# A change to a kernel

A Trainium2 kernel in raw Bass. Each change is traced through the code before it is run; then its result is given, and at the end why.

## The inputs

From the reference program:

~~~python
kernel_name = 'mk_seq_postln_d1_jaxref_r8_343fdb'
_drawn_inputs = setup_inputs
def setup_inputs(seed: int=0):
    np.random.seed(seed)
    _w = jnp.asarray
    def _L0_attn_setup():
        import jax, jax.numpy as jnp
        import numpy as np
        NUM_HEADS = 16
        HIDDEN = 128
        HEAD_DIM = HIDDEN // NUM_HEADS
        B, L = (2, 256)
        key = jax.random.key(seed)
        ks = jax.random.split(key, 5)
        scale = 1.0 / np.sqrt(HIDDEN)
        return {'x': jax.random.normal(ks[0], (B, L, HIDDEN), dtype=jnp.float32), 'Wq': jax.random.normal(ks[1], (HIDDEN, HIDDEN), dtype=jnp.float32) * scale, 'Wk': jax.random.normal(ks[2], (HIDDEN, HIDDEN), dtype=jnp.float32) * scale, 'Wv': jax.random.normal(ks[3], (HIDDEN, HIDDEN), dtype=jnp.float32) * scale, 'Wo': jax.random.normal(ks[4], (HIDDEN, HIDDEN), dtype=jnp.float32) * scale}
    _L0_attn_in = _L0_attn_setup()
    def _L0_ffn_setup():
        import jax, jax.numpy as jnp
        import numpy as np
        B, L, D = (2, 128, 128)
        HID, E, K = (256, 8, 2)
        key = jax.random.key(seed)
        ks = jax.random.split(key, 4)
        std = 0.02
        return {'x': jax.random.normal(ks[0], (B, L, D), dtype=jnp.float32), 'router_scale': jnp.ones((D,), dtype=jnp.float32), 'router_w': jax.random.normal(ks[1], (D, E), dtype=jnp.float32) * std, 'gating_w': jax.random.normal(ks[2], (E, 2, HID, D), dtype=jnp.float32) * std, 'linear_w': jax.random.normal(ks[3], (E, HID, D), dtype=jnp.float32) * std, 'per_expert_scale': jnp.ones((E,), dtype=jnp.float32)}
    _L0_ffn_in = _L0_ffn_setup()
    _d = {'L0_attn_x': _L0_attn_in['x'], 'L0_attn_Wq': _L0_attn_in['Wq'], 'L0_attn_Wk': _L0_attn_in['Wk'], 'L0_attn_Wv': _L0_attn_in['Wv'], 'L0_attn_Wo': _L0_attn_in['Wo'], 'L0_ffn_router_scale': _L0_ffn_in['router_scale'], 'L0_ffn_router_w': _L0_ffn_in['router_w'], 'L0_ffn_gating_w': _L0_ffn_in['gating_w'], 'L0_ffn_linear_w': _L0_ffn_in['linear_w'], 'L0_ffn_per_expert_scale': _L0_ffn_in['per_expert_scale']}
    _x0 = _d['L0_attn_x']
    _d['L0_attn_x'] = jax.random.normal(jax.random.fold_in(jax.random.key(seed), 1), (1, 2048, 128), dtype=_x0.dtype)
    del _x0
    return _d
def setup_inputs(seed=0):
    import zlib
    import numpy as np
    out = dict(_drawn_inputs(seed))
    spreads = {'L0_ffn_router_scale': (1.0, 0.6), 'L0_ffn_per_expert_scale': (1.0, 0.6)}
    factors = {'L0_attn_Wq': 3.459,
     'L0_ffn_router_w': 8.0,
     'L0_ffn_gating_w': 8.0,
     'L0_ffn_linear_w': 8.0}
    for name, (base, spread) in spreads.items():
        noise = np.random.default_rng([zlib.crc32(name.encode()), seed]).standard_normal(out[name].shape)
        drawn = base * np.exp(spread * noise) if base else spread * noise
        out[name] = jnp.asarray(drawn.astype(out[name].dtype))
    for name, factor in factors.items():
        out[name] = (out[name] * factor).astype(out[name].dtype)
    return out
~~~

## The kernel

This version passes the check below. Parts that the changes do not touch are left out, as marked.

~~~python
from contextlib import ExitStack
import concourse.bass as bass
from concourse import mybir
from concourse.alu_op_type import AluOpType as ALU
F32 = mybir.dt.float32
F32R = mybir.dt.float32r
BF16 = mybir.dt.bfloat16
I32 = mybir.dt.int32
U32 = mybir.dt.uint32
ACT = mybir.ActivationFunctionType
AX = mybir.AxisListType
P = 128
D = 128
T = 2048
CHUNKS = T // P
GROUP = 4
GROUPS = CHUNKS // GROUP
PAIR = 2
PAIRS = CHUNKS // PAIR
PE_PAIRS = (3, 5, 6, 7)
POOL_PAIRS = (1, 2, 4)
V_PAIR = PAIRS - 1
H, HD = 16, 8
HE = HD + 1
KV = H * HE * HD
HEADS = [(0, 6), (6, 12), (12, 16)]
E, K, HID = 8, 2, 256
HB = HID // P
REGION = T + P
SPARE = E * REGION
BUFS = 8
FULL = T * K // P
TILES = FULL + E - 1
ROUNDS, REST = divmod(TILES, BUFS)
NSPARE = TILES - FULL
PADS = E + NSPARE
ROW = D + 2
LN_EPS, RMS_EPS, DEN_MIN = 1e-5, 1e-6, 1e-6
BELOW = -3.0e38
CONST = {}
# ... lines 41 to 45 left out
NCONST = _at
class Steps:
    def __init__(self, eng, sem):
        self.eng, self.sem, self.base, self.n = eng, sem, 0, 0
    def start(self, base):
        self.base, self.n = base, 0
    def ready(self, last=0):
        self.eng.wait_ge(self.sem, self.base + self.n - last)
    def did(self, ins):
        ins.then_inc(self.sem, 1)
        self.n += 1
    def chain(self, ins):
        self.did(ins)
        self.ready()
def build(nc, xT, x, wqkv, wo, rw, rscale, pes, gate_w, lin_w, consts, out):
    zbuf = nc.dram_tensor("zbuf", (SPARE + NSPARE * P, ROW), F32, kind="Internal").ap()
    both = nc.dram_tensor("both", (K * T + PADS * P, D), F32, kind="Internal").ap()
    with ExitStack() as ctx:
        def sb(name, shape, dt=F32):
            return ctx.enter_context(nc.sbuf_tensor(name, shape, dt))
        def bank(name, shape):
            return ctx.enter_context(nc.psum_tensor(name, shape, F32))
        def sem(name):
            return ctx.enter_context(nc.semaphore(name))
        C = sb("C", [P, NCONST])
        def const(name):
            a, b = CONST[name]
            return C[:, a:b]
# ... lines 74 to 111 left out
        root = sb("root", [P, GROUPS, 2, GROUP])
        shift = sb("shift", [P, CHUNKS])
        R = {n: sb("r_" + n, [P, GROUP, E]) for n in ("eq1", "key1", "rest", "eq2", "key2")}
        R1 = {n: sb("r_" + n, [P, GROUP]) for n in ("m1", "k1", "m2", "k2", "gap", "dlog", "elog", "esum")}
        ind = sb("ind", [P, GROUP * E], BF16)
        stri_b = sb("stri_b", [P, P], BF16)
        ones_b = sb("ones_b", [P, P], BF16)
        ind12 = sb("ind12", [P, K, GROUP, E])
        R["ind1"], R["ind2"] = ind12[:, 0], ind12[:, 1]
        pe12 = sb("pe12", [P, K, GROUP, E])
        pe_of = sb("pe_of", [P, K, GROUP])
        w12 = sb("w12", [P, K, GROUP])
        base = sb("base", [P, E])
        pos12 = sb("pos12", [P, K, GROUP, E])
# ... lines 126 to 135 left out
        past = sb("past", [1, TILES, E])
        pskip = sb("pskip", [1, TILES, E])
        te_f = sb("te_f", [1, TILES])
        tr_f = sb("tr_f", [1, TILES])
        tr_g = sb("tr_g", [1, TILES])
        te_g = sb("te_g", [1, TILES])
        tile_e = sb("tile_e", [1, TILES], I32)
        tile_r = sb("tile_r", [1, TILES], I32)
        zin = sb("zin", [P, BUFS, ROW])
        zin_hi = sb("zin_hi", [P, 2, P], F32R)
        zin_lo = sb("zin_lo", [P, 2, P], F32R)
        gelu = sb("gelu", [P, 2, HID])
        act = sb("act", [P, 2, HID])
        actT = sb("actT", [P, 2, HB, P])
        yout = sb("yout", [P, BUFS, D])
        pl = sb("pl", [P, CHUNKS, K, D])
        s1, s2, res = pl[:, :, 0], pl[:, :, 1], pl[:, :, 0]
        fstat = sb("fstat", [P, CHUNKS, 6])
        fmv = sb("fmv", [P, CHUNKS, 2])
        fvar = sb("fvar", [P, CHUNKS])
        frs = sb("frs", [P, CHUNKS])
        fshift = sb("fshift", [P, CHUNKS])
        B = [bank(f"bank{i}", [P, 512]) for i in range(8)]
        qkv_ps = B[0]
        pre_ps = B[2:5]
        state_ps = B[5][:, 0:H * HE]
        turn_ps = B[1]
        qT_ps, oT_ps = B[1][:, 0:P], B[1][:, P:2 * P]
        inter_ps, rank_ps = B[6][:, 0:H * HE], B[6][:, 256:256 + (GROUP + 1) * E]
        y_ps, lg_ps = B[7][:, 0:D], B[7][:, 256:256 + GROUP * E]
        sum_ps = {g: B[i][:, 0:PAIR * D] for i, g in enumerate(PE_PAIRS)}
        gate_ps, zinT_ps, actT_ps, yout_ps = B[0:2], B[2:4], B[4:6], B[6:8]
        w_loaded = sem("w_loaded")
        c_loaded = sem("c_loaded")
        wr_loaded = sem("wr_loaded")
        wg_loaded = [sem(f"wg_loaded{i}") for i in range(GROUP)]
        wl_loaded = sem("wl_loaded")
        xT_loaded = [sem(f"xT_loaded{j}") for j in range(GROUP)]
        x_loaded = sem("x_loaded")
        set_up = sem("set_up")
        pool_set_up = sem("pool_set_up")
        state_zero = sem("state_zero")
        qkv_done = sem("qkv_done")
        act_in = sem("act_in")
        phi_done = sem("phi_done")
        kv_done = sem("kv_done")
        qTp_done = sem("qTp_done")
        qT_done = sem("qT_done")
        pre_done = sem("pre_done")
        pre_used = sem("pre_used")
        state_used = sem("state_used")
        inter_done = sem("inter_done")
        state_done = sem("state_done")
        inter_used = sem("inter_used")
        o_done = sem("o_done")
        oTp_done = sem("oTp_done")
        oT_done = sem("oT_done")
        y_done = sem("y_done")
        summed = sem("summed")
        den_done = sem("den_done")
        rden_done = sem("rden_done")
        y_used = sem("y_used")
        negm_done = sem("negm_done")
        ssq_done = sem("ssq_done")
# ... lines 200 to 206 left out
        lg_done = sem("lg_done")
        lgs_done = sem("lgs_done")
        dlog_done = sem("dlog_done")
        elog_done = sem("elog_done")
        ind_done = sem("ind_done")
        rank_done = sem("rank_done")
        rank_used = sem("rank_used")
        route_done = sem("route_done")
        scattered = sem("scattered")
# ... lines 216 to 249 left out
        def is_last(g):
            return isinstance(g, int) and g == GROUPS - 1
        def z_of(c):
            return rows[:, c, 0, 0:D]
        def total_of(g):
            c = slice(PAIR * g, PAIR * g + PAIR)
            return sum_ps[g].rearrange("p (c d) -> p c d", d=D) if g in PE_PAIRS else s2[:, c, :]
        def exists(g, m):
            return not isinstance(g, int) or 0 <= GROUP * g + m < CHUNKS
        def groups(eng, step, start=lambda g: None):
            for m in range(-3, 6):
                step(0, m, None)
            for g in range(1, GROUPS - 1):
                start(g)
                for m in range(2, 6):
                    step(g, m, m - 2)
            start(GROUPS - 1)
            for m in range(2, 6):
                step(GROUPS - 1, m, m - 2)
        def at(k):
            return slice(k, k + 1) if isinstance(k, int) else bass.ds(k, 1)
        def after(eng, signal, count):
            if not (isinstance(count, int) and count <= 0):
                eng.wait_ge(signal, count)
        def tiles(eng, *stages):
            def step(k, n, rounds=0):
                for lag, stage in stages:
                    if not isinstance(k, int) or 0 <= k - lag < TILES:
                        stage(k - lag, (n - lag) % BUFS, rounds + (n - lag) // BUFS)
            for k in range(REST):
                step(k, k)
            with eng.Fori(0, ROUNDS) as i:
                for b in range(BUFS):
                    step(BUFS * i + (REST + b), REST + b, i)
            for k in range(TILES, TILES + max(lag for lag, _ in stages)):
                step(k, k)
        block = ctx.enter_context(nc.Block())
        @block.sync
        def _(sp):
# ... lines 289 to 297 left out
            def load(g):
                for j in range(GROUP):
                    n = GROUP * g + j
                    sp.wait_ge(qkv_done, n - GROUP + 1)
                    sp.dma_start(xTs[:, j, :], xT[:, bass.ds(n * P, P)]).then_inc(xT_loaded[j], 16)
# ... lines 303 to 324 left out
            sp.wait_ge(padded, 16 * (E + 1))
            sp.wait_ge(scattered, 16 * (K * CHUNKS + 1))
            for b in range(BUFS):
                sp.dma_start(zin[:, b, :], zbuf[bass.ds(first_rows[b], P), :]).then_inc(zin_loaded[b], 16)
# ... lines 329 to 357 left out
        def _(pool):
# ... lines 359 to 365 left out
            def outer(g, m):
                n, s = GROUP * g + m, m % GROUP
                pool.wait_ge(phi_done, n + 1)
                after(pool, pre_done, 3 * (n - GROUP + 1))
                a = v1[:, n % (2 * GROUP), :].rearrange("p (h e) -> p h e", e=HE).unsqueeze(3).to_broadcast([P, H, HE, HD])
                b = qk[:, s, D:2 * D].rearrange("p (h d) -> p h d", d=HD).unsqueeze(2).to_broadcast([P, H, HE, HD])
                pool.tensor_tensor(kv[:, s, :].rearrange("p (h e d) -> p h e d", e=HE, d=HD), a, b,
                                   ALU.mult).then_inc(kv_done, 1)
            def roots(g):
                pool.wait_ge(vare_done, g + 1)
                pool.tensor_tensor(root[:, g], vare[:, g],
                                   const("half").rearrange("p (k c) -> p k c", k=2), ALU.pow).then_inc(root_done, 1)
            def scatter(g, part=range(GROUP)):
                pool.wait_ge(route_done, g + 1)
                for j in part:
                    for r in range(K):
                        pool.indirect_dma_start(
                            zbuf, bass.IndirectOffsetOnAxis(ap=slot[:, g, r, j:j + 1].bitcast(U32), axis=0),
                            rows[:, GROUP * g + j, r, :], None).then_inc(scattered, 16)
            def step(g, m, route):
                if route == 0:
                    if g >= 2:
                        scatter(g - 2, (0,))
                    roots(g - 1)
                if exists(g, m + 2):
                    outer(g, m + 2)
                if route == 0 and g >= 2:
                    scatter(g - 2, (1,))
                if route == 2 and g >= 2:
                    scatter(g - 2, (2, 3))
            for m in range(-2, 2):
                step(0, m, None)
            for g in range(GROUPS):
                for m in range(2, 6):
                    step(g, m, m - 2 if g else None)
            last = GROUPS - 1
            roots(last)
            scatter(last - 1)
            scatter(last)
            def place(k, b):
                pool.wait_ge(yout_done, k + 1)
                pool.sem_inc(scatter_go, 1)
                pool.indirect_dma_start(
                    both, bass.IndirectOffsetOnAxis(ap=zin[:, b, D + 1:D + 2].bitcast(U32), axis=0),
                    yout[:, b, :], None).then_inc(placed[b], 16)
            with pool.Fori(0, ROUNDS) as i:
                for b in range(BUFS):
                    place(BUFS * i + b, b)
            for k in range(BUFS * ROUNDS, TILES):
                place(k, k % BUFS)
            def power(g):
                c = slice(PAIR * g, PAIR * g + PAIR)
                pool.wait_ge(fvar_done, g + 1)
                pool.tensor_tensor(frs[:, c], fvar[:, c], const("half")[:, 0:PAIR], ALU.pow).then_inc(frs_done, 1)
            def add(g):
                c = slice(PAIR * g, PAIR * g + PAIR)
                pool.wait_ge(pl_loaded[g], 16)
                pool.tensor_tensor(s1[:, c, :], pl[:, c, 0, :], pl[:, c, 1, :], ALU.add).then_inc(s1_done, 1)
            for g in range(PAIRS + 2):
                if g in POOL_PAIRS:
                    add(g)
                if g >= 2:
                    power(g - 2)
        @block.tensor
        def _(pe):
            def project(g, m):
                n = GROUP * g + m
                pe.wait_ge(xT_loaded[m % GROUP], 16 * (g + m // GROUP + 1))
                after(pe, act_in, 3 * n)
                pe.matmul(qkv_ps[:, 0:3 * D], xTs[:, m % GROUP, :], w_qkv[:, :], start=True, stop=True)\
                  .then_inc(qkv_done, 1)
            def prefix(g, m):
                n, s = GROUP * g + m, m % GROUP
                pe.wait_ge(phi_done, n + 1)
                after(pe, oT_done, n - 1)
                pe.transpose(qT_ps, qk[:, s, 0:D], const("ident")).then_inc(qTp_done, 1)
                pe.wait_ge(kv_done, n + 1)
                for b, (h0, h1) in enumerate(HEADS):
                    after(pe, pre_used, 3 * (n - 1) + b + 1 if not isinstance(g, int) or n else 0)
                    c0, c1 = h0 * HE * HD, h1 * HE * HD
                    pe.matmul(pre_ps[b][:, 0:c1 - c0], const("tri"), kv[:, s, c0:c1], start=True, stop=True)\
                      .then_inc(pre_done, 1)
            def state(g, m):
                n, s = GROUP * g + m, m % GROUP
                pe.wait_ge(state_used, n + 1)
                pe.matmul(state_ps, qk[:, s, D:2 * D], v1[:, n % (2 * GROUP), :], start=False, stop=False,
                          skip_group_check=True).then_inc(state_done, 1)
                pe.wait_ge(qT_done, n + 1)
                after(pe, o_done, n)
                pe.matmul(inter_ps, qT[:, m % 2, :], state_m[:, m % 2, :], start=True, stop=True)\
                  .then_inc(inter_done, 1)
            def turn_o(g, m):
                n = GROUP * g + m
                pe.wait_ge(o_done, n + 1)
                pe.wait_ge(qT_done, n + 2 if exists(g, m + 1) else CHUNKS)
                pe.transpose(oT_ps, o[:, m % 2, :], const("ident")).then_inc(oTp_done, 1)
            def put_out(g, m):
                n = GROUP * g + m
                after(pe, y_used, n)
                pe.matmul(y_ps, const("ident"), xs[:, at(n), :].rearrange("p c d -> p (c d)"),
                          start=True, stop=False)
                pe.wait_ge(oT_done, n + 1)
                pe.matmul(y_ps, oT[:, m % 2, :], w_o[:, :], start=False, stop=True).then_inc(y_done, 1)
            def turn_z(g):
                pe.wait_ge(z_done, GROUP * g + GROUP)
                for i in range(GROUP):
                    t = pe.transpose(turn_ps[:, i * P:(i + 1) * P], z_of(GROUP * g + i), const("ident"))
                t.then_inc(zTp_done, 1)
            def logits(g):
                pe.wait_ge(zT_done, g + 1)
                for i in range(GROUP):
                    t = pe.matmul(lg_ps[:, E * i:E * i + E], zT[:, i, :], w_r[:, :], start=True, stop=True)
                t.then_inc(lg_done, 1)
            def turn_last_z():
                pe.wait_ge(z_done, CHUNKS - GROUP // 2)
                for i in range(GROUP // 2):
                    t = pe.transpose(turn_ps[:, i * P:(i + 1) * P], z_of(CHUNKS - GROUP + i), const("ident"))
                t.then_inc(zTp_done, 1)
                pe.wait_ge(v_z_done, GROUP // 2)
                pe.wait_ge(act_in, 3 * CHUNKS)
                for i in range(GROUP // 2, GROUP):
                    t = pe.transpose(qkv_ps[:, i * P:(i + 1) * P], z_of(CHUNKS - GROUP + i), const("ident"))
                t.then_inc(zTp_done, 1)
            def last_logits():
                for i in range(GROUP):
                    if i % (GROUP // 2) == 0:
                        pe.wait_ge(zT_done, GROUPS + i // (GROUP // 2))
                    t = pe.matmul(lg_ps[:, E * i:E * i + E], zT[:, i, :], w_r[:, :], start=True, stop=True)
                t.then_inc(lg_done, 1)
            def ranks(g):
                pe.wait_ge(ind_done, g + 1)
                if g:
                    pe.wait_ge(rank_used, g)
                pe.matmul(rank_ps, const("ones")[0:1, :],
                          base[0:1, :].unsqueeze(1).to_broadcast([1, GROUP + 1, E]), start=True, stop=False)
                n = GROUP * E
                pe.matmul(rank_ps[:, 0:n], stri_b[:, :], ind[:, :], start=False, stop=False)
                for by in range(1, GROUP + 1):
                    mm = pe.matmul(rank_ps[:, by * E:], ones_b[:, :], ind[:, 0:n + E - by * E], start=False,
                                   stop=by == GROUP)
                mm.then_inc(rank_done, 1)
            def clear_state():
                pe.wait_ge(c_loaded, 16)
                pe.wait_ge(set_up, 1)
                pe.matmul(state_ps, zero[:, 0:P], zero[:, :], start=True, stop=False, skip_group_check=True)\
                  .then_inc(state_zero, 1)
            pe.wait_ge(w_loaded, 16)
            def step(g, m, route):
                if route == 2:
                    if exists(g, m - 1):
                        prefix(g, m - 1)
                    if exists(g, m + 3):
                        project(g, m + 3)
                    pe.wait_ge(qT_done, GROUP * g + m if exists(g, m - 1) else CHUNKS)
                    turn_z(g - 1)
                    if exists(g, m - 1):
                        state(g, m - 1)
                    pe.wait_ge(y_used, GROUP * g + m - 2 if exists(g, m - 3) else CHUNKS)
                    logits(g - 1)
                    if exists(g, m - 2):
                        turn_o(g, m - 2)
                        pe.wait_ge(lgs_done, g)
                        put_out(g, m - 2)
                    return
                first = isinstance(g, int) and g == 0 and m == 1
                if exists(g, m + 3) and not first:
                    project(g, m + 3)
                if isinstance(g, int) and g == 0 and m == -1:
                    clear_state()
                if exists(g, m - 1):
                    prefix(g, m - 1)
                if first:
                    project(g, m + 3)
                if exists(g, m - 2):
                    turn_o(g, m - 2)
                if route == 3 and exists(g, m - 1):
                    pe.wait_ge(o_done, GROUP * g + m - 1)
                    ranks(g - 1)
                    pe.wait_ge(rank_used, g)
                if exists(g, m - 1):
                    state(g, m - 1)
                if exists(g, m - 2):
                    if isinstance(g, int) and g == 0 and m == 2:
                        pe.wait_ge(set_up, 5)
                        pe.wait_ge(wr_loaded, 32)
                        pe.wait_ge(x_loaded, 16)
                    put_out(g, m - 2)
                if route == 3 and not exists(g, m - 1):
                    ranks(g - 1)
            groups(pe, step)
            last = GROUPS - 1
            turn_last_z()
            last_logits()
            ranks(last)
            expert = [pe.alloc_register(f"expert{b}") for b in range(4)]
            def look_up(k, b):
                pe.reg_load(expert[b % 4], tile_e[0:1, at(k)])
            def expert_of(b):
                return pe.snap(expert[b % 4], min_val=0, max_val=E - 1)
            def turn_in(k, b, rnd):
                pe.wait_ge(zin_loaded[b], 16 * (rnd + 1))
                pe.transpose(zinT_ps[b % 2][:, 0:P], zin[:, b, 0:D], const("ident")).then_inc(zinTp_done, 1)
            def gates(k, b, rnd):
                e = expert_of(b)
                hi, lo = w_hi[:, bass.ds(e, 1), :], w_lo[:, bass.ds(e, 1), :]
                hi, lo = (w.rearrange("p e h -> p (e h)") for w in (hi, lo))
                pe.wait_ge(zin_lo_done, k + 1)
                g = gate_ps[b % 2][:, :]
                pe.matmul(g, zin_hi[:, b % 2, :], hi, start=True, stop=False)
                pe.matmul(g, zin_hi[:, b % 2, :], lo, start=False, stop=False)
                pe.matmul(g, zin_lo[:, b % 2, :], hi, start=False, stop=True).then_inc(gate_done, 1)
                if not isinstance(k, int) or k + 1 < TILES:
                    look_up(k + 1, b + 1)
            def output(k, b, rnd):
                e = expert_of(b)
                pe.wait_ge(actT_done, k + 1)
                for h in range(HB):
                    mm = pe.matmul(yout_ps[b % 2][:, 0:D], actT[:, b % 2, h, :],
                                   w_l[:, bass.ds(e * (HB * D) + h * D, D)], start=(h == 0), stop=(h == HB - 1))
                mm.then_inc(yp_done, 1)
            def turn_act(k, b, rnd):
                pe.wait_ge(act_done, k + 1)
                for h in range(HB):
                    mm = pe.transpose(actT_ps[b % 2][:, h * P:(h + 1) * P], act[:, b % 2, h * P:(h + 1) * P],
                                      const("ident"))
                mm.then_inc(actTp_done, 1)
# ... lines 592 to 608 left out
        def _(ac):
            def inputs(g, m):
                n = GROUP * g + m
                ac.wait_ge(qkv_done, n + 1)
                after(ac, phi_done, n - 1)
                ac.activation(eqk[:, m % 2, :], qkv_ps[:, 0:2 * D], ACT.Exp).then_inc(act_in, 1)
                ac.activation(rqk[:, m % 2, :], qkv_ps[:, 0:2 * D], ACT.Relu).then_inc(act_in, 1)
                after(ac, state_done, n - 2 * GROUP + 1)
                after(ac, kv_done, n - 2 * GROUP + 1)
                ac.activation(v1[:, n % (2 * GROUP), :].rearrange("p (h e) -> p h e", e=HE)[:, :, 0:HD],
                              qkv_ps[:, 2 * D:3 * D].rearrange("p (h d) -> p h d", d=HD),
                              ACT.Copy).then_inc(act_in, 1)
            def copy_qT(g, m):
                n = GROUP * g + m
                ac.wait_ge(qTp_done, n + 1)
                after(ac, inter_done, n - 1)
                ac.copy(qT[:, m % 2, :], qT_ps).then_inc(qT_done, 1)
            def copy_oT(g, m):
                n = GROUP * g + m
                ac.wait_ge(oTp_done, n + 1)
                after(ac, y_done, n - 1)
                ac.copy(oT[:, m % 2, :], oT_ps).then_inc(oT_done, 1)
            def copy_y(g, m):
                n = GROUP * g + m
                ac.wait_ge(y_done, n + 1)
                after(ac, z_done, n - 2 * GROUP + 1)
                ac.activation(y[:, n % (2 * GROUP), :], y_ps, ACT.Identity,
                              accum_out=ysum[:, n:n + 1]).then_inc(y_used, 1)
            def spread(g, chunks=range(GROUP)):
                ac.wait_ge(negm_done, g + 2 if is_last(g) and GROUP - 1 in chunks else g + 1)
                for c in range(GROUP * g + chunks[0], GROUP * g + chunks[-1] + 1):
                    after(ac, ssq_done, c)
                    ac.activation(junk[:, :], y[:, c % (2 * GROUP), :], ACT.Square, bias=negm[:, c:c + 1],
                                  accum_out=ssq[:, c:c + 1]).then_inc(ssq_done, 1)
            def normalise(g, chunks=range(GROUP)):
                ac.wait_ge(shift_done, g + 1)
                ac.wait_ge(root_done, g + 1)
                for i in chunks:
                    c = GROUP * g + i
                    ac.activation(rows[:, c, :, 0:D],
                                  y[:, c % (2 * GROUP), :].unsqueeze(1).to_broadcast([P, K, D]), ACT.Identity,
                                  bias=shift[:, c:c + 1], scale=root[:, g, 0, i:i + 1]).then_inc(z_done, 1)
            def copy_zT(g):
                ac.wait_ge(zTp_done, g + 1)
                ac.copy(zT[:, :, :].rearrange("p c t -> p (c t)"), turn_ps[:, :]).then_inc(zT_done, 1)
            def copy_last_zT():
                for half, turned in enumerate((turn_ps, qkv_ps)):
                    chunks = slice(half * GROUP // 2, (half + 1) * GROUP // 2)
                    ac.wait_ge(zTp_done, GROUPS + half)
                    ac.copy(zT[:, chunks, :].rearrange("p c t -> p (c t)"),
                            turned[:, chunks.start * P:chunks.stop * P]).then_inc(zT_done, 1)
            def copy_logits(g):
                ac.wait_ge(lg_done, g + 1)
                ac.copy(lgs[:, :, :].rearrange("p c e -> p (c e)"), lg_ps).then_inc(lgs_done, 1)
            def exp_logits(g):
                ac.wait_ge(dlog_done, g + 1)
                ac.activation(R1["elog"][:, :], R1["dlog"][:, :], ACT.Exp).then_inc(elog_done, 1)
            def split_weights(i):
                ac.wait_ge(wg_loaded[i], 16)
                for e in range(i * E // GROUP, (i + 1) * E // GROUP):
                    ac.copy(w_hi[:, e, :], w_g[:, e, :]).then_inc(w_hi_done, 1)
            ac.preload_act_table_set("exp_and_others")
            ac.wait_ge(pool_set_up, 1)
            def step(g, m, route):
                if route == 1:
                    if exists(g, m - 1):
                        copy_qT(g, m - 1)
                    if exists(g, m - 2):
                        copy_oT(g, m - 2)
                    if exists(g, m + 3):
                        inputs(g, m + 3)
                    normalise(g - 1)
                elif route == 2:
                    if exists(g, m - 1):
                        copy_qT(g, m - 1)
                    copy_zT(g - 1)
                    if exists(g, m + 3):
                        inputs(g, m + 3)
                    copy_logits(g - 1)
                    if exists(g, m - 2):
                        copy_oT(g, m - 2)
                else:
                    if exists(g, m + 3):
                        inputs(g, m + 3)
                    if exists(g, m - 1):
                        copy_qT(g, m - 1)
                    if exists(g, m - 2):
                        copy_oT(g, m - 2)
                if route == 0:
                    spread(g - 1)
                if route == 3 and is_last(g):
                    spread(g, (2,))
                if exists(g, m - 2):
                    copy_y(g, m - 2)
                if route == 2:
                    exp_logits(g - 1)
                    if is_last(g):
                        spread(g, (0, 1))
                if route == 3:
                    if is_last(g):
                        spread(g, (3,))
                if isinstance(g, int) and g == 0 and m >= 2:
                    split_weights(m - 2)
# ... lines 712 to 719 left out
            def split_zin(k, b, rnd):
                ac.wait_ge(zinTp_done, k + 1)
                ac.copy(zin_hi[:, b % 2, :], zinT_ps[b % 2][:, 0:P]).then_inc(zin_hi_done, 1)
            def gelu_gate(k, b, rnd):
                ac.wait_ge(gate_done, k + 1)
                ac.activation(gelu[:, b % 2, :], gate_ps[b % 2][:, 0:HID], ACT.Gelu_apprx_tanh).then_inc(gelu_done, 1)
            def copy_actT(k, b, rnd):
                ac.wait_ge(actTp_done, k + 1)
                ac.copy(actT[:, b % 2, :, :].rearrange("p h t -> p (h t)"), actT_ps[b % 2][:, 0:HID])\
                  .then_inc(actT_done, 1)
# ... lines 730 to 738 left out
        def _(ve):
# ... lines 740 to 748 left out
            ve.wait_ge(rs_loaded, 16)
            ve.tensor_scalar(w_r[:, :], w_r0[:, :], w_rs[:, 0:1], None, ALU.mult).then_inc(set_up, 1)
            st.chain(ve.tensor_copy(base[:, :], const("ebase")))
            def heads(t, n=H):
                return t.rearrange("p (h e) -> p h e", e=HE)
            def features(g, m):
                n, s = GROUP * g + m, m % GROUP
                ve.wait_ge(act_in, 3 * (n + 1))
                after(ve, state_done, n - GROUP + 1)
                after(ve, kv_done, n - GROUP + 1)
                ve.scalar_tensor_tensor(out=qk[:, s, :], in0=eqk[:, m % 2, :], scalar=1.0, in1=rqk[:, m % 2, :],
                                        op0=ALU.min, op1=ALU.add).then_inc(phi_done, 1)
            def mask_state(g, m):
                n = GROUP * g + m
                if isinstance(g, int) and n < 1:
                    ve.wait_ge(state_zero, 1)
                else:
                    ve.wait_ge(state_done, n)
                after(ve, inter_done, n - 1)
                ve.tensor_tensor(state_m[:, m % 2, :], state_ps, const("block"), ALU.mult).then_inc(state_used, 1)
            def attend(g, m, between):
                n, s = GROUP * g + m, m % GROUP
# ... lines 771 to 773 left out
                for b, (h0, h1) in enumerate(HEADS):
# ... lines 775 to 779 left out
                    ve.tensor_tensor(
                        prod[:, h0 * HE * HD:h1 * HE * HD].rearrange("p (h e d) -> p h e d", e=HE, d=HD),
                        pre_ps[b][:, 0:cols].rearrange("p (h e d) -> p h e d", e=HE, d=HD),
                        q[:, h0:h1, :].unsqueeze(2).to_broadcast([P, nh, HE, HD]), ALU.mult).then_inc(pre_used, 1)
                    between(b)
                ve.wait_ge(pre_used, 3 * (n + 1))
                after(ve, inter_used, n)
                ve.tensor_reduce(num[:, :], prod[:, :].rearrange("p (c d) -> p c d", d=HD), AX.X,
                                 ALU.add).then_inc(summed, 1)
                between(3)
                if exists(g, m + 1):
# ... lines 791 to 794 left out
                after(ve, o_done, n)
                ve.tensor_tensor(inter_ps, inter_ps, num[:, :], ALU.add).then_inc(inter_used, 1)
                between(5)
                ve.wait_ge(inter_used, n + 1)
                ve.tensor_scalar(den[:, :], heads(inter_ps)[:, :, HD], DEN_MIN, None, ALU.max).then_inc(den_done, 1)
                between(6)
                ve.wait_ge(den_done, n + 1)
# ... lines 802 to 805 left out
                ve.tensor_tensor(o[:, m % 2, :].rearrange("p (h d) -> p h d", d=HD), heads(inter_ps)[:, :, 0:HD],
                                 rden[:, :].unsqueeze(2).to_broadcast([P, H, HD]), ALU.mult).then_inc(o_done, 1)
                between(8)
            def by_token(t):
                return t.unsqueeze(2).to_broadcast([P, GROUP, E])
            def by_rank(t):
                return t.unsqueeze(1).to_broadcast([P, K, GROUP, E])
            def tt(out, a, b, op, last=0):
                st.ready(last)
                st.did(ve.tensor_tensor(out, a, b, op))
            def ts(out, a, s1, s2, op0, op1=None, last=0):
                st.ready(last)
                st.did(ve.tensor_scalar(out, a, s1, s2, op0) if op1 is None else
                       ve.tensor_scalar(out, a, s1, s2, op0, op1))
            def reduce(out, a, op, last=0):
                st.ready(last)
                st.did(ve.tensor_reduce(out, a, AX.X, op))
            def inverse(out, a, last=0):
                st.ready(last)
                st.did(ve.reciprocal(out, a))
            def copy(out, a, last=0):
                st.ready(last)
                st.did(ve.tensor_copy(out, a))
            desc = const("desc").rearrange("p (c e) -> p c e", e=E)
            A = {n: t[:, :, :] for n, t in R.items()} | {n: t[:, :] for n, t in R1.items()}
            def cols(g):
                return slice(GROUP * g, GROUP * g + GROUP)
            def mean(g, a, b):
                ve.wait_ge(y_used, GROUP * g + b)
                c = slice(GROUP * g + a, GROUP * g + b)
                ve.tensor_scalar(negm[:, c], ysum[:, c], -1.0 / D, None, ALU.mult).then_inc(negm_done, 1)
            def mean_and_variance(g, i):
                if i == 1:
                    mean(g, 0, GROUP)
                if i == 4:
                    ve.wait_ge(ssq_done, GROUP * g + GROUP)
                    ts(vare[:, g, 0], ssq[:, cols(g)], 1.0 / D, LN_EPS, ALU.mult, ALU.add)
                if i == 5:
                    inverse(vrec[:, :], vare[:, g, 0])
                if i == 6:
                    tt(vrel[:, :], ssq[:, cols(g)], vrec[:, :], ALU.mult)
                if i == 7:
                    st.ready()
                    ve.tensor_scalar(vare[:, g, 1], vrel[:, :], D * RMS_EPS, None, ALU.add)\
                      .then_inc(vare_done, 1)
            def shifts_of(g):
                ve.wait_ge(root_done, g + 1)
                ve.wait_ge(negm_done, g + 2 if is_last(g) else g + 1)
                ve.tensor_tensor(shift[:, cols(g)], negm[:, cols(g)], root[:, g, 0], ALU.mult)\
                  .then_inc(shift_done, 1)
            def choose(g, i):
                logit = lgs[:, :, :]
                if i == 3:
                    ve.wait_ge(lgs_done, g + 1)
                    reduce(A["m1"], logit, ALU.max)
                if i == 4:
                    tt(A["eq1"], logit, by_token(A["m1"]), ALU.is_equal)
                    tt(A["key1"], A["eq1"], desc, ALU.mult)
                if i == 5:
                    reduce(A["k1"], A["key1"], ALU.max)
                    tt(A["ind1"], desc, by_token(A["k1"]), ALU.is_equal)
                if i == 6:
                    st.ready()
                    st.did(ve.scalar_tensor_tensor(out=A["rest"], in0=A["ind1"], scalar=BELOW, in1=logit,
                                                   op0=ALU.mult, op1=ALU.add))
                    reduce(A["m2"], A["rest"], ALU.max)
                if i == 7:
                    tt(A["eq2"], A["rest"], by_token(A["m2"]), ALU.is_equal)
                    tt(A["key2"], A["eq2"], desc, ALU.mult)
                if i == 8:
                    reduce(A["k2"], A["key2"], ALU.max)
                    tt(A["ind2"], desc, by_token(A["k2"]), ALU.is_equal)
                    tt(A["gap"], A["m2"], A["m1"], ALU.subtract, last=1)
                    st.ready(1)
                    ve.tensor_tensor(ind[:, :].rearrange("p (c e) -> p c e", e=E), A["ind1"], A["ind2"],
                                     ALU.add).then_inc(ind_done, 1)
                    st.ready()
                    ve.tensor_tensor(A["dlog"], A["gap"], root[:, g, 1], ALU.mult).then_inc(dlog_done, 1)
            def weigh_and_place(g, i):
                if i == 0:
                    ve.wait_ge(elog_done, g + 1)
                    ts(A["esum"], A["elog"], 1.0, None, ALU.add)
                if i == 1:
                    inverse(w12[:, 0], A["esum"])
                if i == 2:
                    ve.wait_ge(rank_done, g + 1)
                    ve.wait_ge(ind_done, g + 1)
                    tt(pos12[:, :, :, :],
                       by_rank(rank_ps[:, 0:GROUP * E].rearrange("p (c e) -> p c e", e=E)), ind12[:, :, :, :],
                       ALU.mult, last=1)
                    st.ready()
                    ve.tensor_copy(base[:, :], rank_ps[:, GROUP * E:]).then_inc(rank_used, 1)
                if i == 3:
                    tt(pe12[:, :, :, :], pes_b[:, :].unsqueeze(1).unsqueeze(1).to_broadcast([P, K, GROUP, E]),
                       ind12[:, :, :, :], ALU.mult)
                if i == 4:
                    tt(w12[:, 1], w12[:, 0], A["elog"], ALU.mult, last=1)
                    reduce(pe_of[:, :, :], pe12[:, :, :, :], ALU.add, last=1)
                if i == 6:
                    tt(rows[:, cols(g), :, D].rearrange("p c r -> p r c"), w12[:, :, :], pe_of[:, :, :], ALU.mult)
                if i == 7:
                    st.ready()
                    ve.tensor_reduce(slot[:, g], pos12[:, :, :, :], AX.X, ALU.max).then_inc(route_done, 1)
            behind = range(GROUP // 2, GROUP)
            def normalise_behind():
                g = GROUPS - 1
                ve.wait_ge(shift_done, GROUPS)
                for i in behind:
                    c = GROUP * g + i
                    ve.tensor_scalar(rows[:, c, :, 0:D],
                                     y[:, c % (2 * GROUP), :].unsqueeze(1).to_broadcast([P, K, D]),
                                     root[:, g, 0, i:i + 1], shift[:, c:c + 1], ALU.mult, ALU.add)\
                      .then_inc(v_z_done, 1)
            def centre(g, i):
                if i == 1:
                    shifts_of(g)
            parts = (mean_and_variance, centre, choose, weigh_and_place)
            def step(g, m, route):
                def between(i):
                    if route == 2 and i == 5 and is_last(g):
                        mean(g, 0, GROUP - 1)
                    if route is not None:
                        parts[route](g - 1, i)
                if exists(g, m - 1):
                    attend(g, m - 1, between)
                else:
                    if exists(g, m + 2):
                        features(g, m + 2)
                    if isinstance(g, int) and g == 0 and m == 0:
                        mask_state(0, 0)
                    for i in range(9):
                        if route == 3 and i == 2:
                            mean(g, GROUP - 1, GROUP)
                        if route == 3 and i == 5:
                            mean_and_variance(g, 4)
                        if route == 3 and i == 6:
                            mean_and_variance(g, 5)
                            mean_and_variance(g, 6)
                            mean_and_variance(g, 7)
                        if route == 3 and i == 8:
                            shifts_of(g)
                            normalise_behind()
                        between(i)
            groups(ve, step)
            last = GROUPS - 1
            for part in parts[2:]:
                for i in range(9):
                    part(last, i)
            ve.wait_ge(rank_used, GROUPS)
            ve.tensor_copy(cnt_i[:, :], base[:, :]).then_inc(cnt_done, 1)
            st.chain(ve.scalar_tensor_tensor(out=nt_f[:, :], in0=base[:, :], scalar=float(P - 1),
                                             in1=const("ebase"), op0=ALU.add, op1=ALU.subtract))
            st.chain(ve.tensor_copy(nt_i[:, :], nt_f[:, :]))
            st.chain(ve.tensor_scalar(nt_s[:, :], nt_i[:, :], P.bit_length() - 1, None, ALU.arith_shift_right))
            st.chain(ve.tensor_copy(ntile[:, :], nt_s[:, :]))
            cum = ntile
            for by, nxt in ((1, cumA), (2, cumB), (4, cumC)):
                st.did(ve.tensor_copy(nxt[:, 0:by], cum[:, 0:by]))
                st.chain(ve.tensor_tensor(nxt[:, by:E], cum[:, by:E], cum[:, 0:E - by], ALU.add))
                cum = nxt
            st.chain(ve.tensor_scalar(skip[:, :], ntile[:, :], float(-P), float(REGION), ALU.mult, ALU.add))
            a, b = CONST["tile"]
            num_t = C[0:1, a:b]
            tt(past[:, :, :], cum[0:1, :].unsqueeze(1).to_broadcast([1, TILES, E]),
               num_t.unsqueeze(2).to_broadcast([1, TILES, E]), ALU.is_le)
            st.ready()
            tt(pskip[:, :, :], past[:, :, :], skip[0:1, :].unsqueeze(1).to_broadcast([1, TILES, E]), ALU.mult)
            st.ready()
            st.chain(ve.tensor_reduce(te_f[:, :], past[:, :, :], AX.X, ALU.add))
            st.chain(ve.tensor_reduce(tr_f[:, :], pskip[:, :, :], AX.X, ALU.add))
            st.chain(ve.tensor_scalar(te_g[:, :], te_f[:, :], float(E - 1), None, ALU.min))
# ... lines 977 to 985 left out
            def rest_zin(k, b, rnd):
                ve.wait_ge(zin_hi_done, k + 1)
                ve.tensor_tensor(zin_lo[:, b % 2, :], zinT_ps[b % 2][:, 0:P], zin_hi[:, b % 2, :].bitcast(F32),
                                 ALU.subtract).then_inc(zin_lo_done, 1)
            def activate(k, b, rnd):
                ve.wait_ge(gelu_done, k + 1)
                ve.scalar_tensor_tensor(out=act[:, b % 2, :], in0=gelu[:, b % 2, :], scalar=zin[:, b, D:D + 1],
                                        in1=gate_ps[b % 2][:, HID:2 * HID], op0=ALU.mult, op1=ALU.mult)\
                  .then_inc(act_done, 1)
            def take(k, b, rnd):
                ve.wait_ge(yp_done, k + 1)
                ve.tensor_copy(yout[:, b, :], yout_ps[b % 2][:, 0:D]).then_inc(yout_done, 1)
            tiles(ve, (0, rest_zin), (3, take), (1, activate))
            ve.wait_ge(v_z_done, GROUP // 2)
            ve.wait_ge(z_done, CHUNKS - GROUP // 2)
            def total(g):
                c = slice(PAIR * g, PAIR * g + PAIR)
                if g in POOL_PAIRS:
                    ve.wait_ge(s1_done, POOL_PAIRS.index(g) + 1)
                else:
                    ve.wait_ge(pl_loaded[g], 16)
                    ve.tensor_tensor(s1[:, c, :], pl[:, c, 0, :], pl[:, c, 1, :], ALU.add).then_inc(s1v_done, 1)
                    ve.wait_ge(s1v_done, sum(h not in PE_PAIRS + POOL_PAIRS for h in range(g + 1)))
                ve.tensor_tensor(s2[:, c, :], s1[:, c, :], z_of(c), ALU.add).then_inc(s2_done, 1)
            def statistics(g):
                if g in PE_PAIRS:
                    ve.wait_ge(sum_done, PE_PAIRS.index(g) + 1)
                else:
                    ve.wait_ge(s2_done, sum(h not in PE_PAIRS for h in range(g + 1)))
                for j in range(PAIR):
                    ve.bn_stats(fstat[:, PAIR * g + j, :], total_of(g)[:, j, :]).then_inc(fstat_done, 1)
            def aggregate(g):
                ve.wait_ge(fstat_done, PAIR * (g + 1))
                for i in range(PAIR * g, PAIR * g + PAIR):
                    ve.bn_aggr(fmv[:, i, :], fstat[:, i, :]).then_inc(fmv_done, 1)
            def variances(g):
                c = slice(PAIR * g, PAIR * g + PAIR)
                ve.wait_ge(fmv_done, PAIR * (g + 1))
                ve.tensor_scalar(fvar[:, c], fmv[:, c, 1], LN_EPS, None, ALU.add).then_inc(fvar_done, 1)
            def shifts(g):
                c = slice(PAIR * g, PAIR * g + PAIR)
                ve.wait_ge(frs_done, g + 1)
                ve.scalar_tensor_tensor(out=fshift[:, c], in0=fmv[:, c, 0], scalar=-1.0, in1=frs[:, c],
                                        op0=ALU.mult, op1=ALU.mult).then_inc(fshift_done, 1)
            for g in range(PAIRS + 2):
                if g < PAIRS and g not in PE_PAIRS:
# ... lines 1032 to 1041 left out
            for j in range(PAIR):
                i = PAIR * V_PAIR + j
                ve.tensor_scalar(res[:, i, :], total_of(V_PAIR)[:, j, :], frs[:, i:i + 1], fshift[:, i:i + 1],
                                 ALU.mult, ALU.add).then_inc(res_v_done, 1)
def constants():
    import numpy as np
    c = np.zeros((P, NCONST), np.float32)
    i = np.arange(P)
    def put(name, v):
        a, b = CONST[name]
        c[:, a:b] = v
# ... lines 1053 to 1057 left out
    put("desc", np.tile(E - np.arange(E), GROUP)[None, :])
# ... lines 1059 to 1064 left out
def kernel(**inputs):
# ... lines 1066 to 1085 left out
    args = [nc.dram_tensor("in_" + k, v.shape, F32, kind="ExternalInput").ap() for k, v in arrays.items()]
    out = nc.dram_tensor("out_0", (T, D), F32, kind="ExternalOutput").ap()
# ... lines 1088 to 1091 left out
~~~

## The check

Each version is built for the chip and then run in the instruction-level simulator with its race detector on. The run must end, and the outputs must be finite and agree with the reference within bounds. A version can fail by a data race, a semaphore race, a deadlock, NaN or inf, wrong values, a read of memory that it has not written, or a refusal by the build. The simulator fills memory that was never written with NaN and refuses most reads of bytes that still belong to an earlier tile.

## Change 1, to the kernel above

~~~diff
--- before.py
+++ after.py
@@ -160,9 +160,9 @@
         pre_ps = B[2:5]
         state_ps = B[5][:, 0:H * HE]
         turn_ps = B[1]
-        qT_ps, oT_ps = B[1][:, 0:P], B[1][:, P:2 * P]
+        qT_ps = B[1][:, 0:P]
         inter_ps, rank_ps = B[6][:, 0:H * HE], B[6][:, 256:256 + (GROUP + 1) * E]
-        y_ps, lg_ps = B[7][:, 0:D], B[7][:, 256:256 + GROUP * E]
+        y_ps, oT_ps, lg_ps = B[7][:, 0:D], B[7][:, D:D + P], B[7][:, 256:256 + GROUP * E]
         sum_ps = {g: B[i][:, 0:PAIR * D] for i, g in enumerate(PE_PAIRS)}
         gate_ps, zinT_ps, actT_ps, yout_ps = B[0:2], B[2:4], B[4:6], B[6:8]
         w_loaded = sem("w_loaded")
@@ -437,7 +437,7 @@
             def prefix(g, m):
                 n, s = GROUP * g + m, m % GROUP
                 pe.wait_ge(phi_done, n + 1)
-                after(pe, oT_done, n - 1)
+                after(pe, qT_done, n)
                 pe.transpose(qT_ps, qk[:, s, 0:D], const("ident")).then_inc(qTp_done, 1)
                 pe.wait_ge(kv_done, n + 1)
                 for b, (h0, h1) in enumerate(HEADS):
@@ -450,6 +450,8 @@
                 pe.wait_ge(state_used, n + 1)
                 pe.matmul(state_ps, qk[:, s, D:2 * D], v1[:, n % (2 * GROUP), :], start=False, stop=False,
                           skip_group_check=True).then_inc(state_done, 1)
+            def inter(g, m):
+                n = GROUP * g + m
                 pe.wait_ge(qT_done, n + 1)
                 after(pe, o_done, n)
                 pe.matmul(inter_ps, qT[:, m % 2, :], state_m[:, m % 2, :], start=True, stop=True)\
@@ -457,14 +459,13 @@
             def turn_o(g, m):
                 n = GROUP * g + m
                 pe.wait_ge(o_done, n + 1)
-                pe.wait_ge(qT_done, n + 2 if exists(g, m + 1) else CHUNKS)
+                after(pe, y_used, n)
                 pe.transpose(oT_ps, o[:, m % 2, :], const("ident")).then_inc(oTp_done, 1)
             def put_out(g, m):
                 n = GROUP * g + m
-                after(pe, y_used, n)
+                pe.wait_ge(oT_done, n + 1)
                 pe.matmul(y_ps, const("ident"), xs[:, at(n), :].rearrange("p c d -> p (c d)"),
                           start=True, stop=False)
-                pe.wait_ge(oT_done, n + 1)
                 pe.matmul(y_ps, oT[:, m % 2, :], w_o[:, :], start=False, stop=True).then_inc(y_done, 1)
             def turn_z(g):
                 pe.wait_ge(z_done, GROUP * g + GROUP)
@@ -518,14 +519,13 @@
                         project(g, m + 3)
                     pe.wait_ge(qT_done, GROUP * g + m if exists(g, m - 1) else CHUNKS)
                     turn_z(g - 1)
-                    if exists(g, m - 1):
-                        state(g, m - 1)
-                    pe.wait_ge(y_used, GROUP * g + m - 2 if exists(g, m - 3) else CHUNKS)
+                    turn_o(g, m - 2)
+                    state(g, m - 1)
+                    inter(g, m - 1)
+                    put_out(g, m - 2)
+                    pe.wait_ge(y_used, GROUP * g + m - 1)
                     logits(g - 1)
-                    if exists(g, m - 2):
-                        turn_o(g, m - 2)
-                        pe.wait_ge(lgs_done, g)
-                        put_out(g, m - 2)
+                    pe.wait_ge(lgs_done, g)
                     return
                 first = isinstance(g, int) and g == 0 and m == 1
                 if exists(g, m + 3) and not first:
@@ -538,20 +538,21 @@
                     project(g, m + 3)
                 if exists(g, m - 2):
                     turn_o(g, m - 2)
-                if route == 3 and exists(g, m - 1):
-                    pe.wait_ge(o_done, GROUP * g + m - 1)
-                    ranks(g - 1)
-                    pe.wait_ge(rank_used, g)
                 if exists(g, m - 1):
                     state(g, m - 1)
+                if route == 3:
+                    ranks(g - 1)
+                elif exists(g, m - 1):
+                    inter(g, m - 1)
                 if exists(g, m - 2):
                     if isinstance(g, int) and g == 0 and m == 2:
                         pe.wait_ge(set_up, 5)
                         pe.wait_ge(wr_loaded, 32)
                         pe.wait_ge(x_loaded, 16)
                     put_out(g, m - 2)
-                if route == 3 and not exists(g, m - 1):
-                    ranks(g - 1)
+                if route == 3 and exists(g, m - 1):
+                    pe.wait_ge(rank_used, g)
+                    inter(g, m - 1)
             groups(pe, step)
             last = GROUPS - 1
             turn_last_z()
@@ -882,11 +883,6 @@
                     st.ready()
                     ve.tensor_tensor(A["dlog"], A["gap"], root[:, g, 1], ALU.mult).then_inc(dlog_done, 1)
             def weigh_and_place(g, i):
-                if i == 0:
-                    ve.wait_ge(elog_done, g + 1)
-                    ts(A["esum"], A["elog"], 1.0, None, ALU.add)
-                if i == 1:
-                    inverse(w12[:, 0], A["esum"])
                 if i == 2:
                     ve.wait_ge(rank_done, g + 1)
                     ve.wait_ge(ind_done, g + 1)
@@ -896,11 +892,15 @@
                     st.ready()
                     ve.tensor_copy(base[:, :], rank_ps[:, GROUP * E:]).then_inc(rank_used, 1)
                 if i == 3:
+                    ve.wait_ge(elog_done, g + 1)
+                    ts(A["esum"], A["elog"], 1.0, None, ALU.add)
                     tt(pe12[:, :, :, :], pes_b[:, :].unsqueeze(1).unsqueeze(1).to_broadcast([P, K, GROUP, E]),
-                       ind12[:, :, :, :], ALU.mult)
+                       ind12[:, :, :, :], ALU.mult, last=1)
                 if i == 4:
+                    inverse(w12[:, 0], A["esum"], last=1)
+                    reduce(pe_of[:, :, :], pe12[:, :, :, :], ALU.add, last=1)
+                if i == 5:
                     tt(w12[:, 1], w12[:, 0], A["elog"], ALU.mult, last=1)
-                    reduce(pe_of[:, :, :], pe12[:, :, :, :], ALU.add, last=1)
                 if i == 6:
                     tt(rows[:, cols(g), :, D].rearrange("p c r -> p r c"), w12[:, :, :], pe_of[:, :, :], ALU.mult)
                 if i == 7:
@@ -917,7 +917,7 @@
                                      root[:, g, 0, i:i + 1], shift[:, c:c + 1], ALU.mult, ALU.add)\
                       .then_inc(v_z_done, 1)
             def centre(g, i):
-                if i == 1:
+                if i == 3:
                     shifts_of(g)
             parts = (mean_and_variance, centre, choose, weigh_and_place)
             def step(g, m, route):
~~~

### Trace

1. The diff, hunk by hunk.
 - Bank views: `oT_ps` moves from `B[1][:, P:2 * P]` to `B[7][:, D:D + P]`, columns 128 to 255, between `y_ps` (0 to 127) and `lg_ps` (256 to 287).
 - `prefix`: the wait `oT_done, n - 1` becomes `qT_done, n`.
 - `state` is split, and the `inter_ps` matmul becomes `inter`.
 - `turn_o`: the `qT_done` wait is replaced by `after(pe, y_used, n)`. `put_out`: the `y_used` wait goes, and `oT_done, n + 1` moves ahead of the first matmul.
 - PE `step`, route 2: new order `turn_z`, `turn_o`, `state`, `inter`, `put_out`, wait `y_used`, `logits`, wait `lgs_done`.
 - PE `step`, other routes: `ranks` moves after `state`; on route 3 `inter` comes after `put_out`, behind `rank_used`.
 - Vector `weigh_and_place`: the `elog` work moves from i = 0, 1, 4 to i = 3, 4, 5.
 - Vector `centre`: i = 1 becomes i = 3.
 No hunk touches the Scalar engine's block.

2. Bank 7. It has three users now: the transpose into `oT_ps`, the matmuls into `y_ps` and `lg_ps`, and the Scalar reads of all three. The Trainium skill's PSUM page says that a TensorE write and a ScalarE read of one bank and quadrant at once is a collision, whatever the columns. Can PE write while `copy_oT` reads? `put_out` begins with `pe.wait_ge(oT_done, n + 1)`, so the copy has finished. Can `turn_o(n)` write while `copy_y(n-1)` reads? `after(pe, y_used, n)` holds it. For n = 0 that wait is skipped, and no earlier `copy_y` exists. For n = 5, y_used >= 5 means that chunk 4 has been read. Both are ordered.

3. Accumulation bits in bank 7. A transpose there clears the bits of the bank. `put_out` issues its `start=True` and `stop=True` matmuls with nothing between them on PE, and `turn_o` of the next chunk comes later in the queue. The same PSUM page says that matmuls start and complete in program order. No open group is disturbed.

4. Bank 1. In the `groups` steps it now holds `qT_ps` and `turn_ps`. `prefix(n)` waits `qT_done >= n`, so `copy_qT(n-1)` has read it. On route 3, could `prefix` overwrite `turn_ps` while `copy_zT` reads? `logits(g-1)` on the preceding step waits `zT_done` >= g, and PE passes that before the next `prefix`. Ordered.

5. The first trips, routes None, at g = 0. At m = 2, PE does `prefix(0,1)`, `turn_o(0,0)` on o_done >= 1, `state(0,1)`, `inter(0,1)`, then `put_out(0,0)` on oT_done >= 1. Scalar at m = 2 takes the `else` branch: `inputs(0,5)`, `copy_qT(0,1)`, `copy_oT(0,0)`, then `copy_y(0,0)`. `copy_oT` needs oTp_done >= 1, which PE gives before `put_out`. `inputs(0,5)` needs qkv_done >= 6, and PE's `project(0,5)` is first in its own step. This order runs through m = 5.

6. Routes 0 and 1 at g = 1 (m = 2 and 3). On route 1 Scalar does `copy_qT(1,2)`, `copy_oT(1,1)`, `inputs(1,6)`, `normalise(0)`, `copy_y(1,1)`. `normalise(0)` waits `shift_done`, which Vector now issues at `between(3)` of its attend, right after the reduce into `num`. The printed waits before that point are on products of the prefix matmuls (partly left out: attend), and none of them needs `normalise`. After route 1, oT_done has counted chunks 0 to 5, so it stands at 6, and y_used heads for 6.

7. Route 2, first met at g = 1, m = 4. PE's order by the new lines:
 `turn_z(g - 1)`, `turn_o(g, m - 2)`, `state`, `inter`, `put_out(g, m - 2)`, `pe.wait_ge(y_used, GROUP * g + m - 1)`, `logits(g - 1)`.
 `put_out(1,2)` has n = 6 and waits oT_done >= 7. `logits(0)` is behind that wait in PE's own queue, and it alone can bring lg_done to 1.

8. Which instruction brings oT_done to 7? `copy_oT(1,2)` on Scalar. Its route 2 branch, which no hunk alters, reads in order: `copy_qT(g, m - 1)`, `copy_zT(g - 1)`, `inputs(g, m + 3)`, `copy_logits(g - 1)`, and only then `copy_oT(g, m - 2)`. `copy_logits(0)` opens with `ac.wait_ge(lg_done, g + 1)`, that is lg_done >= 1. The Scalar queue is strict FIFO by the Trainium skill's ScalarE queue statement, so `copy_oT(1,2)` cannot pass it.

9. Is there another source? lg_done is incremented by `logits` and by `last_logits`; the latter runs after `groups(pe, step)`. oT_done is incremented in `copy_oT` only, among the printed lines. Before step (1, 4) it is at 6, one short. So PE waits for oT_done 7, Scalar waits for lg_done 1, and each increment lies behind the other's wait. In the old order `logits(g - 1)` came before `turn_o` and `put_out`, which fitted Scalar's order.

10. A second cycle in the same step: `logits(0)` also waits y_used >= 4 + 4 - 1 = 7. Chunk 6's increment is `copy_y(1,2)`, which on Scalar follows `copy_logits(0)` too. Even if `copy_oT` were free, this wait would close the same loop.

11. Could the Scalar step take a branch other than route 2? Lines 712 to 719, with the call that runs it, are left out; but `step` is printed whole, and `copy_logits` has its only printed use inside this branch, ahead of `copy_oT`. Every route 2 trip has that order.

12. Route 3. `ranks(g-1)` writes bank 6 after `turn_o(m-2)`, whose wait o_done >= 4g + m - 1 equals the removed one, so Vector's last read of `inter_ps` is over. `inter(m-1)` then waits `rank_used, g`. At the last step, where chunk m - 1 does not exist, `ranks` still runs and `turn_o` still covers it.

13. `weigh_and_place`. At i = 3, `esum` is written and then `pe12` with `last=1`, which need not follow `esum`. At i = 4, `inverse(..., last=1)` waits until all but one are done, so `esum` is in; `reduce` with `last=1` covers `pe12`. At i = 5, `w12[:, 1]` with `last=1` covers the inverse. At i = 6, `last=0` covers everything. The number of `did` calls is unchanged, so `st.base` sums are as before.

14. Forecast. No fault is found before step (1, 4). There, PE's `put_out(1,2)` and Scalar's `copy_logits(0)` are predicted to wait on each other on every schedule, with the `y_used` wait a second loop behind it. The run should stop with no engine able to advance.

Verdict before the run: it deadlocks (chance of passing: 2 in 100).

### Result

The version deadlocked.

~~~text
DeadlockException: Deadlock detected!
simulate(): machine quiescent with 14 timeline(s) still parked — deadlock:
  Core 0: ACT waits for PE, PE waits for ACT.
  The program has branches, so an instruction said to be still to come may never run.
  Core 0: ACT is stuck at I-2001 (TensorCopy, kernel.py:663): lg_done (Sem145) is 0 and must be >= 1. PE I-947 (Matmult, kernel.py:478) would add 1, but comes 6 instructions after I-940, where PE is stuck; 3 more instructions would add to it.
  Core 0: PE is stuck at I-940 (Matmult, kernel.py:467): oT_done (Sem130) is 6 and must be >= 7. ACT I-2004 (TensorCopy, kernel.py:631) would add 1, but comes 2 instructions after I-2001, where ACT is stuck; 9 more instructions would add to it.
  Core 0: SP is stuck at I-92 (EventSemaphore, just before kernel.py:315): cnt_done (Sem155) is 0 and must be >= 1. DVE I-3035 (TensorCopy, kernel.py:955) would add 1, but comes 259 instructions after I-2565, where DVE is stuck.
  Core 0: DVE is stuck at I-2565 (EventSemaphore, just before kernel.py:823): lgs_done (Sem146) is 0 and must be >= 1. ACT I-2001 (TensorCopy, kernel.py:663) would add 1, but ACT is stuck at it; 3 more instructions would add to it.
  Core 0: PL is stuck at I-490 (EventSemaphore, just before kernel.py:372): phi_done (Sem118) is 11 and must be >= 12. DVE I-2610 (TensorScalarPtr, kernel.py:760) would add 1, but 
~~~

## Trying a fix

Steps 7 to 10 found it: PE at I-940 is `put_out(1,2)`, needing oT_done 7 against 6, and ACT at I-2001 is `copy_logits(0)`, needing lg_done 1. Scalar's route 2 must copy oT and y before the logits, since step 10's `y_used` wait closes the loop too.

~~~diff
--- before.py
+++ after.py
@@ -686,5 +686,4 @@
                     if exists(g, m + 3):
                         inputs(g, m + 3)
-                    copy_logits(g - 1)
                     if exists(g, m - 2):
                         copy_oT(g, m - 2)
@@ -703,4 +702,5 @@
                     copy_y(g, m - 2)
                 if route == 2:
+                    copy_logits(g - 1)
                     exp_logits(g - 1)
                     if is_last(g):
~~~

Scalar now runs `copy_oT`, `copy_y`, `copy_logits`, `exp_logits`, matching PE's turn, output, logits. Vector waits later for `lgs_done` in `choose`, but chunk 6 needs only its preceding attend, and `mask_state` for chunk 7 likely lies there too. The last group's `mean` needs y_used 15, given before the logits copy. Counts stay unchanged. Left-out attend lines, or a race behind the deadlock, remain the risk; passing looks likely. Chance of passing: 88 in 100.

The patched version passed the check.

The run bears out Scalar's route 2 order as the fault; the patched version was not run on a chip. The patch cures it, since `copy_oT` and `copy_y` no longer stand behind `copy_logits`; PE's own `y_used` wait makes `copy_y` come before the logits. No part of the change is lost; the logits copy can no longer go ahead of `copy_oT` and `copy_y`. The forecast's place for `mask_state` was a guess at left-out lines, and the pass does not show it.

## Why change 1 failed

The deciding rule is the code's wait order on two queues: an engine cannot reach an increment that stands behind its own unmet wait. The Trainium skill calls ScalarE strict FIFO, says that matmuls run in program order, and lists unsatisfiable waits as a hang cause, so a chip would hang too (not run). Before the change, `logits(g - 1)` stood ahead of `turn_o` and `put_out`, matching the Scalar order.

The trace in hindsight. Steps 7 to 9 decided it, and the message bears out their counts. Step 10's second loop is sound by the code but was not run, since PE stopped earlier. The patched version keeps that `y_used` wait and meets it, because `copy_y` now precedes `copy_logits`.

Step 2 is false in "It has three users now": `yout_ps` is `B[6:8]`, so the later `output` matmuls also write bank 7. This does not touch the finding. Step 6 is also false in that the printed waits before `between(3)` are all on products of the prefix matmuls: `after(ve, inter_used, n)` waits for Vector's own add into `inter_ps` for the previous chunk. That add does not need this step's `normalise(0)`, so the finding stands.

Steps 6 and 11 leaned on lines left out of `attend` and the Scalar block. The result settles step 11's doubt: the Scalar engine did stop in `copy_logits`, ahead of `copy_oT`.

To carry over. When instructions are reordered on one in-order engine, pair each wait with the instruction that raises it and check that the partner engine's unchanged order does not put that instruction behind a wait on something now issued later.
